# A change to a kernel

A Trainium2 kernel in raw Bass. Each change is traced through the code before it is run; then its result is given, and at the end why.

## The inputs

From the reference program:

~~~python
kernel_name = 'mk_adj_resnorm_d1_adj_r2_8d99d3'
~~~

The reference program's inputs, by name, type and shape:

~~~text
x: float32 [2048, 256]
adj: int32 [2048, 2048]
nodemask: int32 [2048]
L0_gnn_h_target: float32 [2048, 256]
L0_gnn_ln1_scale: float32 [256]
L0_gnn_ln1_bias: float32 [256]
L0_gnn_Wq: float32 [256, 256]
L0_gnn_bq: float32 [256]
L0_gnn_Wk: float32 [256, 256]
L0_gnn_bk: float32 [256]
L0_gnn_Wv: float32 [256, 256]
L0_gnn_bv: float32 [256]
L0_gnn_Wo: float32 [256, 256]
L0_gnn_bo: float32 [256]
L0_gnn_ln2_scale: float32 [256]
L0_gnn_ln2_bias: float32 [256]
L0_gnn_W1: float32 [256, 1024]
L0_gnn_W2: float32 [1024, 256]
~~~

## The kernel

This version passes the check below. Parts that the changes do not touch are left out, as marked.

~~~python
from contextlib import ExitStack
import concourse.bass as bass
from concourse import mybir
ALU = mybir.AluOpType
ACT = mybir.ActivationFunctionType
AX = mybir.AxisListType
F32 = mybir.dt.float32
F16 = mybir.dt.float16
BF16 = mybir.dt.bfloat16
I32 = mybir.dt.int32
U32 = mybir.dt.uint32
P = 128
EPS = 1e-5
NEG = -1e30
LOWEST = -3.0e38
ds = bass.ds
def graph_attention(nc, x, adj, nodemask, h_target, ln1_scale, ln1_bias, Wq, bq, Wk, bk, Wv, bv, Wo, bo,
                    ln2_scale, ln2_bias, W1, W2, out):
    N, D = x.shape
    H = 8
    HD = D // H
    DF = W1.shape[1]
    TILES = N // P
    DK = D // P
    FK = DF // P
    CH = 512
    CT = CH // P
    CHUNKS = N // CH
    Q_SCALE = 1.0 / float(HD) ** 0.5
    KV = 2 * D
    TAB = 3 * D
    SLOTS = [16, 8, 7, 6, 5, 5, 5, 4, 4, 4, 3, 3, 3, 2, 2, 2]
    CLASSES = [9, 8, 7, 6, 5, 4, 3, 2]
    NCLS = len(CLASSES)
    ROOM = [P * sum(s >= d for s in SLOTS) for d in CLASSES]
    ORDER = list(range(TILES - 1, -1, -1))
    PICKS = 16
    EXT = 2 + PICKS
    COLS = sum(2 + s for s in SLOTS)
    col_of = [sum(2 + s for s in SLOTS[:i]) for i in range(TILES)]
    QUARTERS = 4
    QT = TILES // QUARTERS
    UB = 4
    CW = P // UB
    SEG = 128
    SEGS = N // SEG
    KEY = 4096
    CELLS = QUARTERS * UB
    AR = 4
    ER = 8
    TR = 9
    CR = 3
    YR = 2
    LEAD = 3
    PIECE = 5
    FIRST_ROWS, STEP_ROWS = 15, 6.5
    RING = 62
    HALF = N // 2
    HPG = 4
    GROUPS = H // HPG
    LR = 4
    DENSE_UNITS = TILES * H
    ctx = ExitStack()
    with ctx:
        def sb(name, shape, dt=F32):
            return ctx.enter_context(nc.sbuf_tensor(name, shape, dt))
        def sem(name):
            return ctx.enter_context(nc.semaphore(name))
        kv_dram = nc.dram_tensor("kv_scratch", (N + 1, KV), F32).ap()
        tab_dram = nc.dram_tensor("tab_scratch", (N, TAB), F32).ap()
        ctx_dram = nc.dram_tensor("ctx_scratch", (N, D), F32).ap()
        ident = sb("ident", [P, P])
        minus_half = sb("minus_half", [P, CT])
        mean_ones = sb("mean_ones", [P, CW])
# ... lines 75 to 116 left out
        dense_flag = sb("dense_flag", [1, 1], I32)
        w1_sb = sb("w1_sb", [P, DK, DF])
        w2_sb = sb("w2_sb", [P, FK, D])
        wo_sb = sb("wo_sb", [P, DK, D])
        tab = sb("tab", [P, TR, TAB])
# ... lines 122 to 128 left out
        h2 = sb("h2", [P, 2, D])
        h2_t = sb("h2_t", [P, 2, DK, P])
        gelu_t = sb("gelu_t", [P, 2, FK, P])
        y_sum = sb("y_sum", [P, 2, D])
        y_out = sb("y_out", [P, YR, D])
# ... lines 134 to 137 left out
        shift_late = sb("shift_late", [P, 2, 2])
        bits = gelu_t[:, 1, 0:FK // 2, :].bitcast(I32)
        vals = gelu_t[:, 1, FK // 2:FK, :]
        no_use = gelu_t[:, 0, :, :].rearrange("p a b -> p (a b)").bitcast(BF16)
        arena = sb("arena", [P, RING * KV])
        adj_sb = arena[:, 0:AR * N].bitcast(I32).rearrange("p (r n) -> p r n", r=AR)
# ... lines 144 to 180 left out
        at += DK * N
        q_tile = arena[:, at:at + DK * P].rearrange("p (k n) -> p k n", k=DK)
        at += DK * P
        mask_sb = arena[:, at:at + N // 2].bitcast(BF16)
        at += N // 2
        adj_tile = arena[:, at:at + N].bitcast(I32)
        at += N
        ctx_part = arena[:, at:at + HPG * P]
        at += HPG * P
        ctx_sum = arena[:, at:at + P].rearrange("p (h d) -> p h d", h=HPG)
        ctx_norm = arena[:, at + P:at + P + D]
        at += P + D
        assert at <= RING * KV
        rowmax = sb("rowmax", [P, H, 2])
        negmax = sb("negmax", [P, H])
        sums = sb("sums", [P, H])
        recip = sb("recip", [P, HPG])
        bank = [ctx.enter_context(nc.psum_tensor(f"bank{i}", [P, CH], F32)) for i in range(4)]
        score = [ctx.enter_context(nc.psum_tensor(f"score{i}", [P, HALF], F32)) for i in range(2)]
        banks = [b[:, :] for b in bank] + [score[i][:, j * CH:(j + 1) * CH] for i in range(2) for j in range(2)]
        turn_ps, proj_ps, code_ps = banks[0:2], banks[2:4], banks[4:8]
        ctxt_ps, attn_ps, h2t_ps, ff_ps, hid_ps = banks[0], banks[1], banks[2], banks[3], banks[4:8]
        turned = bank[0:2]
        ctx_ps = bank[2]
        back_ps = bank[3]
        ln_loaded = sem("ln_loaded")
        weights_loaded = sem("weights_loaded")
        late_loaded = sem("late_loaded")
        bias_loaded = sem("bias_loaded")
        x_loaded = [[sem(f"x_loaded{s}{r}") for r in range(2)] for s in range(2)]
        adj_loaded = [sem(f"adj_loaded{r}") for r in range(AR)]
        x_copied = sem("x_copied")
        const_step = sem("const_step")
        ident_ready = sem("ident_ready")
        const_ready = sem("const_ready")
        select_ready = sem("select_ready")
        small_ready = sem("small_ready")
        stat_step = sem("stat_step")
        var_ready = sem("var_ready")
        rstd_step = sem("rstd_step")
        rstd_ready = sem("rstd_ready")
        normed = sem("normed")
        h_turned = sem("h_turned")
# ... lines 224 to 227 left out
        bias_step = sem("bias_step")
        bias_ready = sem("bias_ready")
        kv_saved = [sem(f"kv_saved{r}") for r in range(CT)]
        qh_saved = [sem(f"qh_saved{r}") for r in range(CT)]
# ... lines 232 to 251 left out
        def pieces_of(m):
            edge = SLOTS[ORDER[m]]
            parts = (edge + PIECE - 1) // PIECE
            return [(edge * k // parts, edge * (k + 1) // parts) for k in range(parts)]
# ... lines 256 to 263 left out
        ctxt_turned = sem("ctxt_turned")
        ctxt_copied = sem("ctxt_copied")
        attn_ready = sem("attn_ready")
        res_ready = sem("res_ready")
        y_sum_ready = sem("y_sum_ready")
        stats2_ready = sem("stats2_ready")
        stats3_ready = sem("stats3_ready")
# ... lines 271 to 279 left out
        hidden_ready = sem("hidden_ready")
        gelu_ready = sem("gelu_ready")
        ff_ready = sem("ff_ready")
        y_saved = [sem(f"y_saved{r}") for r in range(YR)]
        late_done = sem("late_done")
# ... lines 285 to 309 left out
        N_LN = 2
        N_WEIGHTS = 6
        N_LATE = 6
        ENGINES = 5
        QK = N // CH
        def wait_alone(eng, semaphore, value):
            eng.wait_ge(semaphore, value)
            eng.sem_inc(lone_waits[eng.engine], 1)
        def is_last(t):
            return isinstance(t, int) and t == TILES - 1
        def read_flag(eng):
            eng.wait_ge(flag_ready, 1)
            return eng.value_load(dense_flag[0:1, 0:1], min_val=0, max_val=1)
        def edges_free(eng, t):
            if t >= ER:
                eng.wait_ge(coded, QK * (t // QT - ER // QT + 1))
                eng.wait_ge(counted, t - ER + 1)
        def pair_of_res(n):
            return n if n < TILES else n + 2
        def pair_of_y(n):
            return pair_of_res(n) + 2
# ... lines 331 to 339 left out
        KEYS, VALUES = 0, 1
# ... lines 341 to 345 left out
        def work_in(stretch):
            stage, m, a, b = stretch
            return (0.6 * (b - a) + 0.1 + (0.7 if b == SLOTS[ORDER[m]] else 0.0) if stage == KEYS else
                    0.6 * (b - a) + (0.65 if a == 0 else 0.35))
# ... lines 350 to 361 left out
        def edge_rows(m):
            return kv_ring[:, ring_at[m]:ring_at[m] + SLOTS[ORDER[m]], :]
        def node_of(n):
            if n >= TILES:
                return node[:, n - TILES:n - TILES + 1]
            at = col_of[ORDER[n]] + 1
            return place_value[:, at:at + 1]
        @block.sync
        def _(sp):
            def load_x(s, c):
                src = (x if s == 0 else h_target).rearrange("(c t p) d -> p c t d", p=P, t=CT)
                sp.dma_start(tok[:, s, c % 2, :, :], src[:, c, :, :]).then_inc(x_loaded[s][c % 2], 16)
            def load_adj(t):
                if t >= AR:
                    sp.wait_ge(edges_ready, t - AR + 1)
                sp.dma_start(adj_sb[:, t % AR, :], adj[t * P:(t + 1) * P, :]).then_inc(adj_loaded[t % AR], 16)
            load_x(0, 0)
            for w, a in enumerate((ln1_scale, ln1_bias)):
                sp.dma_start(ln1_col[:, w, :], a.rearrange("(k p) -> p k", p=P),
                             allow_slow_non_contiguous=True).then_inc(ln_loaded, 16)
            load_x(1, 0)
            for s in range(2):
# ... lines 384 to 386 left out
            sp.dma_start(node_target[:, :, :], nodemask.rearrange("(q u b) -> u q b", q=QUARTERS, b=UB),
                         allow_slow_non_contiguous=True).then_inc(late_loaded, 16)
            for w, a in enumerate((ln2_scale, ln2_bias)):
                sp.dma_start(ln2_col[:, w, :], a.rearrange("(k p) -> p k", p=P),
                             allow_slow_non_contiguous=True).then_inc(late_loaded, 16)
            sp.dma_start(tab_dram[:, 2 * D:TAB], x[:, :]).then_inc(x_copied, 16)
            for c in range(2, CHUNKS):
# ... lines 394 to 399 left out
            for t in range(QT):
                load_adj(QT * (CHUNKS - 1) + t)
            for dst, a in ((wo_sb, Wo), (w1_sb, W1), (w2_sb, W2)):
                sp.dma_start(dst[:, :, :], a.rearrange("(k p) n -> p k n", p=P)).then_inc(late_loaded, 16)
            sp.wait_ge(late_loaded, 16 * N_LATE)
# ... lines 405 to 416 left out
                def load_q(t, g):
                    sp.dma_start(q_tile[:, g, :], q_t[:, g, ds(t * P, P)]).then_inc(q_stacked[g], 16)
                for g in range(GROUPS):
                    load_q(0, g)
                def attend(t):
                    if not is_last(t):
                        wait_alone(sp, mask_ready, t + 1)
                        sp.dma_start(adj_tile, adj[ds((t + 1) * P, P), :]).then_inc(adj_again, 16)
                        for g in range(GROUPS):
                            wait_alone(sp, scores_ready, 2 * (t * H + HPG * (g + 1)))
                            load_q(t + 1, g)
                    wait_alone(sp, ctx_ready, GROUPS * (t + 1))
                    sp.dma_start(ctx_dram[ds(t * P, P), :], ctx_norm[:, :]).then_inc(ctx_saved, 16)
# ... lines 430 to 444 left out
        def _(pool):
            pool.memset(ident[:, :], 0.0).then_inc(const_step, 1)
            pool.wait_ge(const_step, 1)
            pool.affine_select(out=ident[:, :], in_=ident[:, :], compare_op=ALU.not_equal, fill=1.0, base=0,
                               pattern=[[-1, P]], channel_multiplier=1).then_inc(const_step, 1)
            pool.wait_ge(const_step, 2)
            pool.memset(minus_half[:, :], -0.5).then_inc(ident_ready, 1)
            pool.wait_ge(ident_ready, 1)
            def rsqrt1(c, s):
                n = 2 * c + s
                pool.wait_ge(var_ready, 2 * n + 2)
                if c > 0:
                    pool.wait_ge(normed, CT * (n - 1))
                pool.tensor_tensor(rstd[:, s, :], var_eps[:, s, :], minus_half[:, :], ALU.pow).then_inc(rstd_step, 1)
                pool.wait_ge(rstd_step, n + 1)
                pool.tensor_tensor(shift[:, s, :], minus_mean[:, s, :], rstd[:, s, :], ALU.mult).then_inc(rstd_ready, 1)
            def add_v(c):
                for i in range(CT):
                    t = CT * c + i
                    pool.wait_ge(kv_read, t + 1)
                    if t > 0:
                        pool.wait_ge(v_added, t)
                        pool.tensor_tensor(v_total[:, :], v_total[:, :], kv_out[:, i, D:KV], ALU.add).then_inc(v_added, 1)
                    else:
                        pool.tensor_copy(v_total[:, :], kv_out[:, i, D:KV]).then_inc(v_added, 1)
# ... lines 470 to 473 left out
            for k in range(DK):
                pool.tensor_copy(wq_id[:, k, D + k * P:D + (k + 1) * P], ident[:, :]).then_inc(select_ready, 1)
            pool.memset(ones_bf[:, :], 1.0).then_inc(bias_ready, 1)
            pool.memset(bias_rows[:, :], 0.0).then_inc(bias_step, 1)
            pool.wait_ge(bias_loaded, 32)
# ... lines 479 to 486 left out
            pool.wait_ge(bias_step, 11)
            pool.sem_inc(bias_ready, 1)
            pool.memset(key_rows, 0.0).then_inc(const_step, 1)
            pool.iota(row_number[:, 0, :], pattern=[[UB * UB, N // (UB * UB)], [0, UB * UB]], base=0,
# ... lines 491 to 530 left out
            def fetch(m, j):
# ... lines 532 to 535 left out
                if j < 0:
                    if m >= TR:
                        pool.wait_ge(y_sum_ready, m - TR + 1)
                    pool.indirect_dma_start(tab[:, m % TR, :], None, tab_dram[:, :], at).then_inc(gathered[m][piece], 16)
                else:
# ... lines 541 to 544 left out
            def fetch_dense(n):
                t, r = n - TILES, n % TR
                pool.wait_ge(y_sum_ready, n - TR + 1)
                pool.dma_start(tab[:, r, D:TAB], tab_dram[t * P:(t + 1) * P, D:TAB]).then_inc(rows_loaded[r], 16)
            def rsqrt_pair(pair, some):
                pool.wait_ge(centred, pair + 1)
                pool.tensor_tensor(rstd_late[:, pair % 2, some], var_late[:, pair % 2, some], minus_half[:, some],
                                   ALU.pow).then_inc(rstd_late_ready, 1)
            def save(n):
                pool.wait_ge(y_ready, n + 1)
                if n < TILES:
                    at = col_of[ORDER[n]]
                    pool.indirect_dma_start(out[:, :], bass.IndirectOffsetOnAxis(ap=places[:, at:at + 1], axis=0),
                                            y_out[:, n % YR, :], None).then_inc(y_saved[n % YR], 16)
                else:
                    t = n - TILES
                    pool.dma_start(out[t * P:(t + 1) * P, :], y_out[:, n % YR, :]).then_inc(y_saved[n % YR], 16)
            def finish(lo):
                hi = lo + TILES
                for s in range(lo - LEAD, hi + 1):
                    step = s - lo
                    begin = fetched_by[step - 1] if step > -LEAD else 0
                    middle = (begin + fetched_by[step]) // 2 if step > -LEAD else fetched_by[step]
                    if lo == 0:
                        for m, j in rows_to_fetch[begin:middle]:
                            fetch(m, j)
                    else:
                        for n in range(lo if step == -LEAD else s + TR - 1, min(s + TR, hi)):
                            fetch_dense(n)
                    some = slice(0 if s + 1 < hi else 1, 2 if s > lo else 1)
                    if s + 1 >= lo:
                        if s > lo + 1:
                            pool.wait_ge(h2_ready, min(s, hi))
                            pool.wait_ge(y_ready, s - 2)
                        rsqrt_pair(pair_of_res(s + 1) if s + 1 < hi else pair_of_y(s - 1), some)
                    if lo == 0:
                        for m, j in rows_to_fetch[middle:fetched_by[step]]:
                            fetch(m, j)
                    if s > lo:
                        save(s - 1)
                for r in range(YR):
                    pool.wait_ge(y_saved[r], 16 * (hi // YR))
# ... lines 587 to 604 left out
        def _(pe):
            pe.wait_ge(ident_ready, 1)
            def turn_rows(c, s):
                pe.wait_ge(normed, CT * (2 * c + s + 1))
                for half in range(2):
                    n = 4 * c + 2 * s + half
                    if n >= 2:
                        pe.wait_ge(h_copied, DK * (n - 1))
                    for k in range(DK):
                        for i in range(2):
                            mm = pe.transpose(turn_ps[n % 2][:, (2 * k + i) * P:(2 * k + i + 1) * P],
                                              tok[:, s, c % 2, 2 * half + i, k * P:(k + 1) * P], ident[:, :])
                    mm.then_inc(h_turned, 1)
            def project(c, s):
                weights = wkv if s == 0 else wq_id
                for i in range(CT):
                    n = 2 * CT * c + CT * s + i
                    pe.wait_ge(h_copied, DK * (4 * c + 2 * s + i // 2 + 1))
                    if i >= 2:
                        pe.wait_ge(kv_read if s == 0 else qh_read, CT * c + i - 1)
                    elif s == 1:
                        pe.wait_ge(kv_read, CT * c + i + 3)
                    elif c > 0:
                        pe.wait_ge(qh_read, CT * c + i - 1)
                    if s == 1:
                        pe.matmul(proj_ps[n % 2], ones_bf[:, :], bias_rows[:, :], start=True, stop=False)
                    for k in range(DK):
                        mm = pe.matmul(proj_ps[n % 2], h_t[:, s, c % 2, k, i * P:(i + 1) * P], weights[:, k, :],
                                       start=(k == 0 and s == 0), stop=(k == DK - 1))
                    mm.then_inc(projected, 1)
            def make_keys(q):
                if q == 0:
                    pe.wait_ge(const_ready, 5)
                pe.wait_ge(edges_ready, QT * (q + 1))
                for n in range(QK):
                    if q > 0:
                        pe.wait_ge(keys_read, QK * (q - 1) + n + 1)
                    pe.matmul(code_ps[n], ones_bf[:, :], key_rows[:, n * CH:(n + 1) * CH], start=True, stop=False,
                              skip_group_check=True)
                    for j in range(QT):
                        mm = pe.matmul(code_ps[n][CW * j:CW * (j + 1), :], code_weights[:, :],
                                       edges[:, (QT * q + j) % ER, n * CH:(n + 1) * CH], start=False, stop=True,
                                       skip_group_check=True)
                    mm.then_inc(coded, 1)
            turn_rows(0, 0)
            turn_rows(0, 1)
            pe.wait_ge(weights_loaded, 16 * N_WEIGHTS)
            pe.wait_ge(small_ready, 2)
            pe.wait_ge(select_ready, DK)
            pe.wait_ge(bias_ready, 2)
            for c in range(CHUNKS):
                project(c, 0)
                if c > 0:
                    make_keys(c - 1)
                if c + 1 < CHUNKS:
                    turn_rows(c + 1, 0)
                project(c, 1)
                if c + 1 < CHUNKS:
                    turn_rows(c + 1, 1)
            make_keys(QUARTERS - 1)
            pe.wait_ge(const_ready, 6)
            pe.wait_ge(v_added, TILES)
            pe.wait_ge(kv_read, TILES)
            pe.wait_ge(qh_read, TILES)
            pe.matmul(proj_ps[0][0:CW, 0:D], mean_ones[:, :], v_total[:, :], start=True, stop=True).then_inc(mean_projected, 1)
            classes_flat = in_class[:, :, :].rearrange("p k c -> p (k c)")
            pe.wait_ge(classed, 1)
            pe.wait_ge(h_copied, DK * 4 * CHUNKS)
            pe.matmul(turn_ps[0][:, 0:1], classes_flat, ones_bf[:, 0:1], start=True, stop=True).then_inc(class_summed, 1)
            pe.matmul(turn_ps[1][:, 0:P], below[:, :], classes_flat, start=True, stop=False)
            pe.wait_ge(class_spread, 1)
            pe.matmul(turn_ps[1][:, 0:P], class_total[:, :], below[:, :], start=False, stop=True).then_inc(rank_summed, 1)
            pe.wait_ge(spread_ready, NCLS)
            for c in range(CELLS):
                if c % QT == 0:
                    pe.wait_ge(lo_ready, c // QT + 1)
                mm = pe.matmul(proj_ps[1][:, 0:COLS], lo_hot[:, c, :], spread[:, c, :], start=(c == 0), stop=(c == CELLS - 1))
            mm.then_inc(placed, 1)
            pe.wait_ge(tally_ready, 1)
            pe.transpose(turn_ps[0][0:1, 0:P], tally_row[:, :], ident[:, :]).then_inc(tally_turned, 1)
            def turn_context(n):
                pe.wait_ge(context_ready, n + 1)
                if n > 0:
                    pe.wait_ge(ctxt_copied, n)
                for k in range(DK):
                    mm = pe.transpose(ctxt_ps[:, k * P:(k + 1) * P], context[:, n % CR, k * P:(k + 1) * P], ident[:, :])
                mm.then_inc(ctxt_turned, 1)
            def project_out(n):
                pe.wait_ge(ctxt_copied, n + 1)
                if n > 0:
                    pe.wait_ge(res_ready, n)
                for k in range(DK):
                    mm = pe.matmul(attn_ps[:, 0:D], ctx_t[:, n % 2, k, :], wo_sb[:, k, :], start=(k == 0), stop=(k == DK - 1))
                mm.then_inc(attn_ready, 1)
            def turn_h2(n):
                pe.wait_ge(h2_ready, n + 1)
                if n > 0:
                    pe.wait_ge(h2_copied, DK * n)
                for k in range(DK):
                    mm = pe.transpose(h2t_ps[:, k * P:(k + 1) * P], h2[:, n % 2, k * P:(k + 1) * P], ident[:, :])
                mm.then_inc(h2_turned, 1)
            def mlp_in(n, half):
                if half == 0:
                    pe.wait_ge(h2_copied, DK * (n + 1))
                if n >= 2:
                    pe.wait_ge(gelu_ready, 2 * (n - 2) + half + 1)
                for f in range(FK // 2 * half, FK // 2 * (half + 1)):
                    for k in range(DK):
                        mm = pe.matmul(hid_ps[2 * (n % 2) + half][:, f % 4 * P:(f % 4 + 1) * P], w1_sb[:, k, f * P:(f + 1) * P],
                                       h2_t[:, n % 2, k, :], start=(k == 0), stop=(k == DK - 1))
                mm.then_inc(hidden_ready, 1)
            def mlp_out(n, half):
                pe.wait_ge(gelu_ready, 2 * n + half + 1)
                if half == 0 and n > 0:
                    pe.wait_ge(y_sum_ready, n)
                for f in range(FK // 2 * half, FK // 2 * (half + 1)):
                    pe.matmul(ff_ps[:, 0:D], gelu_t[:, n % 2, f, :], w2_sb[:, f, :], start=(f == 0), stop=False,
                              skip_group_check=True)
            def add_h2(n):
                for k in range(DK):
                    mm = pe.matmul(ff_ps[:, k * P:(k + 1) * P], h2_t[:, n % 2, k, :], ident[:, :], start=False, stop=True,
                                   skip_group_check=True)
                mm.then_inc(ff_ready, 1)
            def finish(lo):
                hi = lo + TILES
                for s in range(lo - LEAD, hi):
                    if s >= lo:
                        mlp_in(s, 0)
                    if lo == 0 and lo <= s + 2 < hi:
                        turn_context(s + 2)
                    if s >= lo:
                        mlp_in(s, 1)
                    if lo <= s + 2 < hi:
                        project_out(s + 2)
                    if s >= lo:
                        mlp_out(s, 0)
                        mlp_out(s, 1)
                    if lo <= s + 1 < hi:
                        turn_h2(s + 1)
                    if s >= lo:
                        add_h2(s)
                pe.wait_ge(ff_ready, hi)
            pe.wait_ge(late_loaded, 16 * N_LATE)
            pe.wait_ge(mean_copied, 1)
            finish(0)
            pe.sem_inc(late_done, 1)
            flag = read_flag(pe)
            with pe.If(flag == 0):
                pe.sem_inc(path_done, 1)
            with pe.Else():
                pe.wait_ge(rows_ready, 48)
                for s in range(2):
                    for t in range(TILES):
                        for k in range(DK):
                            n = (s * TILES + t) * DK + k
                            if n >= 2:
                                pe.wait_ge(kt_copied, n - 1)
                            pe.transpose(banks[k][:, 0:P], (k_rows if s == 0 else q_rows)[:, t, k * P:(k + 1) * P],
                                         ident[:, :]).then_inc(kt_turned, 1)
                pe.wait_ge(kt_copied, 2 * DK * TILES)
                def score_half(t, h, half, first):
                    rows = slice(HD * (h % HPG), HD * (h % HPG + 1))
                    if half == 0 and h % HPG == 0:
                        pe.wait_ge(q_stacked[h // HPG], 16 * (t + 1))
                    if not first:
                        pe.wait_ge(masked, 2 * (t * H + h) - 1 + half)
                    for n in range(HALF // CH):
                        col = half * HALF + n * CH
                        mm = pe.matmul(score[half][:, n * CH:(n + 1) * CH], q_tile[rows, h // HPG, :],
                                       kt_all[rows, h // HPG, col:col + CH], start=True, stop=True)
                    mm.then_inc(scores_ready, 1)
                def turn_quarter(t, h, q, first):
                    u = t * H + h
                    if q == 0:
                        pe.wait_ge(probs_ready, u + 1)
                    if not (first and q < 2):
                        pe.wait_ge(copied_act if q % 2 == 0 else copied_dve, 2 * u + q // 2)
                    for i in range(4):
                        b = 4 * q + i
                        mm = pe.transpose(turned[q % 2][:, i * P:(i + 1) * P], dense_logits[:, h % LR, b * P:(b + 1) * P],
                                          ident[:, :])
                    mm.then_inc(quarter_turned, 1)
                def weigh_half(t, h, half, first_tile):
                    u = t * H + h
# ... lines 789 to 793 left out
                    for k in range(2 * half, 2 * half + 2):
                        for j in range(HPG):
                            s = HPG * k + j
                            mm = pe.matmul(ctx_ps[HD * j:HD * (j + 1), (h % HPG) * P:(h % HPG + 1) * P],
                                           v_all[:, s, h * HD:(h + 1) * HD], probs_t[:, h % 2, s, :],
                                           start=(k == 0), stop=(k == TILES // HPG - 1), skip_group_check=True)
                    if half == 1:
                        mm.then_inc(ctx_done, 1)
                def turn_back(n, first):
                    pe.wait_ge(ctx_copied, n + 1)
                    if not first:
                        pe.wait_ge(ctx_step, 2 * n - 1)
                    for i in range(HPG):
                        mm = pe.transpose(back_ps[:, i * P:(i + 1) * P], ctx_part[:, i * P:(i + 1) * P], ident[:, :])
                    mm.then_inc(ctx_back, 1)
                def attend(t):
                    first = isinstance(t, int) and t == 0
                    last = isinstance(t, int) and t == TILES - 1
                    for h in range(H):
# ... lines 813 to 820 left out
                        if more:
                            score_half(ts, hs, 0, False)
                        turn_quarter(t, h, 2, first and h == 0)
                        if before:
                            weigh_half(tw, hw, 1, first)
                        turn_quarter(t, h, 3, first and h == 0)
                        if more:
                            score_half(ts, hs, 1, False)
                        if h == 5:
                            turn_back(GROUPS * t, first)
                        if h == 1 and not first:
                            turn_back(GROUPS * t - 1, False)
                for h in range(3):
                    for half in range(2):
# ... lines 835 to 838 left out
                attend(TILES - 1)
                weigh_half(TILES - 1, H - 1, 0, False)
                weigh_half(TILES - 1, H - 1, 1, False)
                turn_back(GROUPS * TILES - 1, False)
                pe.wait_ge(ctx_rows_ready, 16)
                for t in range(TILES):
                    for k in range(DK):
                        if t * DK + k >= 2:
                            pe.wait_ge(ctxt_kept, t * DK + k - 1)
                        pe.transpose(banks[k][:, 0:P], ctx_rows[:, t, k * P:(k + 1) * P], ident[:, :]).then_inc(ctxt_back, 1)
                pe.wait_ge(ctxt_kept, DK * TILES)
                finish(TILES)
                pe.sem_inc(path_done, 1)
        @block.scalar
        def _(act):
            def normalise(c, s):
                act.wait_ge(rstd_ready, 2 * c + s + 1)
                for i in range(CT):
                    rows = tok[:, s, c % 2, i, :]
                    act.activation(rows, rows, ACT.Identity, bias=shift[:, s, i:i + 1],
                                   scale=rstd[:, s, i:i + 1]).then_inc(normed, 1)
            def copy_turned(c, s):
                if c >= 2:
                    act.wait_ge(projected, 2 * CT * (c - 2) + CT * (s + 1))
                for half in range(2):
                    n = 4 * c + 2 * s + half
                    act.wait_ge(h_turned, n + 1)
                    for k in range(DK):
                        act.activation(h_t[:, s, c % 2, k, half * 2 * P:(half + 1) * 2 * P],
                                       turn_ps[n % 2][:, 2 * k * P:2 * (k + 1) * P], ACT.Identity,
                                       bias=ln1_col[:, 1, k:k + 1], scale=ln1_col[:, 0, k:k + 1]).then_inc(h_copied, 1)
            def copy_projected(c):
                for i in range(CT):
                    n = 2 * CT * c + CT + i
                    act.wait_ge(projected, n + 1)
                    if c > 0:
                        act.wait_ge(qh_saved[i], 16 * c)
                    act.copy(qh_out[:, i, :], proj_ps[n % 2]).then_inc(qh_read, 1)
            def save_rows(c, s):
                for i in range(CT):
                    t = CT * c + i
                    act.wait_ge(kv_read if s == 0 else qh_read, t + 1)
                    if s == 0:
                        act.dma_start(kv_dram[1 + t * P:1 + (t + 1) * P, :], kv_out[:, i, :]).then_inc(kv_saved[i], 16)
                    else:
                        act.dma_start(tab_dram[t * P:(t + 1) * P, 0:KV], qh_out[:, i, :]).then_inc(qh_saved[i], 16)
            def count(q):
                for t in range(QT * q, QT * (q + 1)):
                    act.wait_ge(edges_ready, t + 1)
                    if t > 0:
                        act.wait_ge(counted, t)
                    act.activation(no_use, edges[:, t % ER, :], ACT.Identity, bias=0.0, scale=1.0,
                                   accum_out=tally[:, 0, t:t + 1]).then_inc(counted, 1)
            def load_w(dst, a):
                act.dma_start(dst, a.rearrange("(k p) n -> p k n", p=P)).then_inc(weights_loaded, 16)
            load_w(wkv[:, :, 0:D], Wk)
            load_w(wkv[:, :, D:KV], Wv)
            act.dma_start(node_i[:, :], nodemask.rearrange("(t p) -> p t", p=P),
                          allow_slow_non_contiguous=True).then_inc(weights_loaded, 16)
            load_w(wq_id[:, :, 0:D], Wq)
            for dst, a in ((bqo[:, 0:D], bq), (bqo[:, D:KV], bo)):
# ... lines 900 to 922 left out
            act.wait_ge(mean_copied, 1)
            act.dma_start(kv_dram[0:1, :], row_zero[:, :]).then_inc(mean_saved, 16)
            count(QUARTERS - 1)
            def copy_context(n):
                if n >= 2:
                    act.wait_ge(attn_ready, n - 1)
                if n < TILES:
                    act.wait_ge(ctxt_turned, n + 1)
                    act.copy(ctx_t[:, n % 2, :, :].rearrange("p k n -> p (k n)"), ctxt_ps[:, 0:D]).then_inc(ctxt_copied, 1)
                else:
                    t = n - TILES
                    act.copy(ctx_t[:, n % 2, :, :], q_t[:, :, t * P:(t + 1) * P]).then_inc(ctxt_copied, 1)
            def exponential(m):
                act.wait_ge(shifted, m + 1)
                part = logits[:, m % 3, 0:SLOTS[ORDER[m]], :]
                act.activation(part, part, ACT.Exp).then_inc(exp_done, 1)
            def gelu(n, half):
                act.wait_ge(hidden_ready, 2 * n + half + 1)
                if n >= 2:
                    act.wait_ge(ff_ready, n - 1)
                act.activation(gelu_t[:, n % 2, 4 * half:4 * half + 4, :].rearrange("p a b -> p (a b)"),
                               hid_ps[2 * (n % 2) + half], ACT.Gelu_apprx_tanh).then_inc(gelu_ready, 1)
            def normalise_res(n):
                pair = pair_of_res(n)
                act.wait_ge(shift_late_ready, pair + 1)
                if n >= 2:
                    act.wait_ge(h2_turned, n - 1)
                act.activation(h2[:, n % 2, :], res[:, n % 2, :], ACT.Identity, bias=shift_late[:, pair % 2, 0:1],
                               scale=rstd_late[:, pair % 2, 0:1]).then_inc(h2_ready, 1)
            def normalise_y(n):
                pair = pair_of_y(n)
                act.wait_ge(shift_late_ready, pair + 1)
                if n >= YR:
                    act.wait_ge(y_saved[n % YR], 16 * (n // YR))
                act.activation(y_out[:, n % YR, :], y_sum[:, n % 2, :], ACT.Identity, bias=shift_late[:, pair % 2, 1:2],
                               scale=rstd_late[:, pair % 2, 1:2]).then_inc(y_ready, 1)
            def copy_h2(n):
                act.wait_ge(h2_turned, n + 1)
                if n >= 2:
                    act.wait_ge(ff_ready, n - 1)
                for k in range(DK):
                    act.activation(h2_t[:, n % 2, k, :], h2t_ps[:, k * P:(k + 1) * P], ACT.Identity,
                                   bias=ln2_col[:, 1, k:k + 1], scale=ln2_col[:, 0, k:k + 1]).then_inc(h2_copied, 1)
            def finish(lo):
                hi = lo + TILES
                for s in range(lo - LEAD, hi + 1):
                    if lo <= s + 2 < hi:
                        copy_context(s + 2)
                    if lo <= s < hi:
                        gelu(s, 0)
                        gelu(s, 1)
                    if lo == 0:
                        for stage, m, _, b in edge_work[s]:
                            if stage == KEYS and b == SLOTS[ORDER[m]]:
                                exponential(m)
                    if lo <= s + 1 < hi:
                        normalise_res(s + 1)
                    if s > lo:
                        normalise_y(s - 1)
                    if lo <= s + 1 < hi:
                        copy_h2(s + 1)
                act.wait_ge(y_ready, hi)
# ... lines 985 to 990 left out
            with act.Else():
                for s in range(2):
                    for t in range(TILES):
                        for k in range(DK):
                            act.wait_ge(kt_turned, (s * TILES + t) * DK + k + 1)
                            act.copy((kt_all if s == 0 else q_t)[:, k, t * P:(t + 1) * P],
                                     banks[k][:, 0:P]).then_inc(kt_copied, 1)
                def dense_exponential(t, h, first):
                    act.wait_ge(negmax_ready, t * H + h + 1)
                    if not first and h % HPG == 0:
                        act.wait_ge(ctx_ready, GROUPS * (t - 1) + h // HPG + 1)
                    act.activation(dense_logits[:, h % LR, :], dense_logits[:, h % LR, :], ACT.Exp, bias=negmax[:, h:h + 1],
                                   scale=1.0, accum_out=sums[:, h:h + 1]).then_inc(probs_ready, 1)
                def copy_quarter(t, h, q, free):
                    u = t * H + h
                    act.wait_ge(quarter_turned, QUARTERS * u + q + 1)
                    if q == 0 and not free:
                        act.wait_ge(ctx_done, u - 1)
                    act.copy(probs_t[:, h % 2, 4 * q:4 * q + 4, :].rearrange("p a b -> p (a b)"),
                             turned[q % 2][:, :]).then_inc(copied_act, 1)
                def copy_ctx(n, units, first):
                    act.wait_ge(ctx_done, units)
                    if not first:
                        act.wait_ge(ctx_back, n)
                    act.copy(ctx_part, ctx_ps[:, :]).then_inc(ctx_copied, 1)
                def attend(t):
                    first = isinstance(t, int) and t == 0
                    last = isinstance(t, int) and t == TILES - 1
                    for h in range(H):
                        copy_quarter(t, h, 0, first and h < 2)
                        if not (last and h + 1 == H):
                            dense_exponential(t + (h + 1) // H, (h + 1) % H, first and h + 1 < H)
                        copy_quarter(t, h, 2, True)
                        if h == 4:
                            copy_ctx(GROUPS * t, t * H + HPG, first)
                        if h == 0 and not first:
                            copy_ctx(GROUPS * t - 1, t * H, False)
                dense_exponential(0, 0, True)
                attend(0)
                with act.Fori(1, TILES - 1) as t:
                    attend(t)
                attend(TILES - 1)
                copy_ctx(GROUPS * TILES - 1, DENSE_UNITS, False)
                for t in range(TILES):
                    for k in range(DK):
                        act.wait_ge(ctxt_back, t * DK + k + 1)
                        act.copy(q_t[:, k, t * P:(t + 1) * P], banks[k][:, 0:P]).then_inc(ctxt_kept, 1)
                act.wait_ge(ctxt_kept, DK * TILES)
                finish(TILES)
                act.sem_inc(path_done, 1)
        @block.vector
        def _(dve):
            dve.wait_ge(ident_ready, 1)
            def row_stats(c, s):
                dve.wait_ge(x_loaded[s][c % 2], 16 * (c // 2 + 1))
                for i in range(CT):
                    dve.bn_stats(stats[:, s, i, :], tok[:, s, c % 2, i, :]).then_inc(stat_step, 1)
            def row_moments(c, s):
                base = 2 * CT * (2 * c + s)
                dve.wait_ge(stat_step, base + CT)
                for i in range(CT):
                    dve.bn_aggr(moments[:, s, i, :], stats[:, s, i, :]).then_inc(stat_step, 1)
                dve.wait_ge(stat_step, base + 2 * CT)
                if c > 0:
                    dve.wait_ge(rstd_ready, 2 * c + s - 1)
                dve.tensor_scalar(var_eps[:, s, :], moments[:, s, :, 1], EPS, None, ALU.add).then_inc(var_ready, 1)
                dve.tensor_scalar(minus_mean[:, s, :], moments[:, s, :, 0], -1.0, None, ALU.mult).then_inc(var_ready, 1)
            def add_bias(c, i):
                n, t = 2 * CT * c + i, CT * c + i
                dve.wait_ge(projected, n + 1)
                if c > 0:
                    dve.wait_ge(kv_saved[i], 16 * c)
                    dve.wait_ge(v_added, t - CT + 1)
                dve.scalar_tensor_tensor(out=kv_out[:, i, :], in0=proj_ps[n % 2], scalar=node[:, t:t + 1],
                                         in1=bkv_bc, op0=ALU.mult, op1=ALU.add).then_inc(kv_read, 1)
            def find_edges(t):
                dve.wait_ge(adj_loaded[t % AR], 16 * (t // AR + 1))
                edges_free(dve, t)
                dve.tensor_scalar(edges[:, t % ER, :], adj_sb[:, t % AR, :], 0.0, None, ALU.is_equal).then_inc(edges_ready, 1)
            def pick_bank(q, n):
                dve.wait_ge(coded, QK * q + n + 1)
                for g in range(CH // SEG):
                    at = 8 * (CH // SEG * n + g)
                    pick = dve.max(cand[:, q % 2, at:at + 8], code_ps[n][:, g * SEG:(g + 1) * SEG])
                pick.then_inc(keys_read, 1)
            PER_LIST = 2 + UB + 1 + 3 * UB
# ... lines 1077 to 1089 left out
            def list_edges(q):
                base = PER_LIST * q + 3 + UB
                dve.wait_ge(pick_step, base)
                for b in range(UB):
                    dve.max(ext[:, UB * q + b, 2:10], vals[:, b, :]).then_inc(pick_step, 1)
                for b in range(UB):
                    dve.wait_ge(pick_step, base + b + 1)
                    dve.match_replace(vals[:, b, :], ext[:, UB * q + b, 2:10], vals[:, b, :], 0.0).then_inc(pick_step, 1)
                for b in range(UB):
                    dve.wait_ge(pick_step, base + UB + b + 1)
                    dve.max(ext[:, UB * q + b, 10:18], vals[:, b, :]).then_inc(pick_step, 1)
# ... lines 1101 to 1183 left out
            def spread_class(first, tiles):
                wide = 2 + SLOTS[first]
                dst = spread[:, :, col_of[first]:col_of[first] + tiles * wide].rearrange("p c (g j) -> p c g j", g=tiles)
                dve.tensor_tensor(
                    dst, ext[:, :, 0:wide].rearrange("p c (a j) -> p c a j", a=1).to_broadcast([P, CELLS, tiles, wide]),
                    hi_hot[:, :, first:first + tiles].rearrange("p c (g a) -> p c g a", a=1).to_broadcast(
                        [P, CELLS, tiles, wide]), ALU.mult).then_inc(spread_ready, 1)
            dve.wait_ge(pick_step, listed + 10)
            for d in sorted(set(SLOTS), reverse=True):
                spread_class(SLOTS.index(d), SLOTS.count(d))
            for g in range(CELLS // QT):
# ... lines 1195 to 1241 left out
            def share(m):
                edge = SLOTS[ORDER[m]]
                part = logits[:, m % 3, 0:edge, :]
                dve.wait_ge(exp_done, m + 1)
                dve.tensor_reduce(total[:, :], part.rearrange("p j h -> p h j"), AX.X, ALU.add).then_inc(share_step, 1)
                dve.wait_ge(share_step, 3 * m + 1)
                dve.reciprocal(inverse[:, :], total[:, :]).then_inc(share_step, 1)
                dve.wait_ge(share_step, 3 * m + 2)
                dve.tensor_tensor(part, part, inverse[:, :].rearrange("p (a h) -> p a h", a=1).to_broadcast([P, edge, H]),
                                  ALU.mult).then_inc(share_step, 1)
# ... lines 1252 to 1282 left out
            def weigh_edges(some):
                for stage, m, a, b in some:
                    if stage == KEYS:
                        weigh_keys(m, a, b)
                    else:
                        weigh_values(m, a, b)
            def add_target(n):
                dve.wait_ge(attn_ready, n + 1)
                if n >= TILES:
                    dve.wait_ge(rows_loaded[n % TR], 16 * sum(o % TR == n % TR for o in range(TILES, n + 1)))
                if n >= 2:
                    dve.wait_ge(h2_ready, n - 1)
                dve.tensor_tensor(res[:, n % 2, :], attn_ps[:, 0:D], tab[:, n % TR, D:2 * D], ALU.add).then_inc(res_ready, 1)
            def add_x(n):
                dve.wait_ge(ff_ready, n + 1)
                if n >= 2:
                    dve.wait_ge(y_ready, n - 1)
                dve.scalar_tensor_tensor(out=y_sum[:, n % 2, :], in0=ff_ps[:, 0:D], scalar=node_of(n),
                                         in1=tab[:, n % TR, 2 * D:TAB], op0=ALU.mult, op1=ALU.add).then_inc(y_sum_ready, 1)
            def pair_stats(pair, n_res, n_y):
                r = pair % 2
                if n_y is not None:
                    dve.wait_ge(y_sum_ready, n_y + 1)
                    dve.bn_stats(stats_late[:, 1, :], y_sum[:, n_y % 2, :]).then_inc(stats3_ready, 1)
                if n_res is not None:
# ... lines 1308 to 1321 left out
            def pair_shift(pair, some):
                r = pair % 2
                dve.wait_ge(rstd_late_ready, pair + 1)
                dve.scalar_tensor_tensor(out=shift_late[:, r, some], in0=moments_late[:, r, some, 0], scalar=-1.0,
                                         in1=rstd_late[:, r, some], op0=ALU.mult, op1=ALU.mult).then_inc(shift_late_ready, 1)
            def finish(lo):
                hi = lo + TILES
                for s in range(lo - LEAD, hi + 1):
                    edges_now = edge_work[s - lo] if lo == 0 else []
                    weigh_edges(edges_now[:len(edges_now) // 2])
                    if s > lo:
                        add_x(s - 1)
                    n_res = s + 1 if lo <= s + 1 < hi else None
                    n_y = s - 1 if s > lo else None
                    pair = pair_of_res(s + 1) if s + 1 < hi else pair_of_y(s - 1)
                    if n_res is not None:
                        add_target(n_res)
                    if s + 1 >= lo:
                        pair_stats(pair, n_res, n_y)
                    weigh_edges(edges_now[len(edges_now) // 2:])
                    if s + 1 >= lo:
                        pair_shift(pair, slice(0 if s + 1 < hi else 1, 2 if s > lo else 1))
                dve.wait_ge(shift_late_ready, pair_of_y(hi - 1) + 1)
# ... lines 1345 to 1349 left out
            with dve.Else():
                def make_mask(t, first):
                    dve.wait_ge(adj_again, 16 * (t + 1))
                    if not first:
                        dve.wait_ge(masked, 2 * t * H)
                    dve.tensor_scalar(mask_sb, adj_tile, 0.0, NEG, ALU.is_equal, ALU.mult).then_inc(mask_ready, 1)
                    dve.wait_ge(mask_ready, t + 1)
                def mask_half(t, h, half, free):
                    u = t * H + h
                    if half == 0 and not free:
                        dve.wait_ge(quarter_turned, QUARTERS * (u - LR + 1))
                    if half == 1:
                        dve.wait_ge(masked, 2 * u + 1)
                    wait_alone(dve, scores_ready, 2 * u + half + 1)
                    start = LOWEST if half == 0 else rowmax[:, h, 0:1]
                    dve.tensor_tensor_reduce(dense_logits[:, h % LR, half * HALF:(half + 1) * HALF], score[half][:, :],
                                             mask_sb[:, half * HALF:(half + 1) * HALF], 1.0, start, ALU.add, ALU.max,
                                             rowmax[:, h, half:half + 1]).then_inc(masked, 1)
                def negate(t, h):
                    dve.wait_ge(masked, 2 * (t * H + h) + 2)
                    dve.tensor_scalar(negmax[:, h:h + 1], rowmax[:, h, 1:2], -1.0, None, ALU.mult).then_inc(negmax_ready, 1)
                def copy_quarter(t, h, q, free):
                    u = t * H + h
                    dve.wait_ge(quarter_turned, QUARTERS * u + q + 1)
                    if q == 1 and not free:
                        dve.wait_ge(ctx_done, u - 1)
                    dve.tensor_copy(probs_t[:, h % 2, 4 * q:4 * q + 4, :].rearrange("p a b -> p (a b)"),
                                    turned[q % 2][:, :]).then_inc(copied_dve, 1)
                def normalise(n, g, saved):
                    if saved is not None:
                        dve.wait_ge(ctx_saved, saved)
                    dve.wait_ge(ctx_back, n + 1)
                    dve.tensor_reduce(ctx_sum[:, :, :], back_ps[:, :].rearrange("p (h j d) -> p h d j", h=HPG, j=HPG), AX.X,
                                      ALU.add).then_inc(ctx_step, 1)
                    dve.reciprocal(recip[:, :], sums[:, g * HPG:(g + 1) * HPG]).then_inc(ctx_step, 1)
                    dve.wait_ge(ctx_step, 2 * n + 2)
                    for i in range(HPG):
                        last = dve.tensor_scalar(ctx_norm[:, (g * HPG + i) * HD:(g * HPG + i + 1) * HD], ctx_sum[:, i, :],
                                                 recip[:, i:i + 1], None, ALU.mult)
                    last.then_inc(ctx_ready, 1)
                def attend(t):
                    first = isinstance(t, int) and t == 0
                    last = isinstance(t, int) and t == TILES - 1
                    for h in range(H):
# ... lines 1394 to 1396 left out
                        if more:
                            if hm == 0:
                                make_mask(tm, False)
                            mask_half(tm, hm, 0, free)
                        copy_quarter(t, h, 1, first and h < 2)
                        if more:
                            mask_half(tm, hm, 1, free)
                            negate(tm, hm)
                        copy_quarter(t, h, 3, True)
                        if h == 5:
                            normalise(GROUPS * t, 0, None if first else 16 * t)
                        if h == 1 and not first:
                            normalise(GROUPS * t - 1, 1, None)
                dve.wait_ge(kt_copied, 2 * DK * TILES)
                make_mask(0, True)
                for h in range(2):
                    for half in range(2):
                        mask_half(0, h, half, True)
                    negate(0, h)
                attend(0)
# ... lines 1417 to 1423 left out
_INS = ["x", "adj", "nodemask", "L0_gnn_h_target", "L0_gnn_ln1_scale", "L0_gnn_ln1_bias", "L0_gnn_Wq", "L0_gnn_bq",
        "L0_gnn_Wk", "L0_gnn_bk", "L0_gnn_Wv", "L0_gnn_bv", "L0_gnn_Wo", "L0_gnn_bo", "L0_gnn_ln2_scale",
        "L0_gnn_ln2_bias", "L0_gnn_W1", "L0_gnn_W2"]
def kernel(**inputs):
# ... lines 1428 to 1430 left out
    from concourse.bass_utils import run_bass_kernel_spmd as _run
    nc = _bacc.Bacc("TRN2", target_bir_lowering=False, num_devices=1)
    arrays, args = {}, []
    for name in _INS:
        a = _np.ascontiguousarray(inputs[name])
        arrays[f"in_{name}_dram"] = a
        args.append(nc.dram_tensor(f"in_{name}_dram", a.shape, _mybir.dt.from_np(a.dtype), kind="ExternalInput").ap())
    shape = inputs["x"].shape
    args.append(nc.dram_tensor("out_0_dram", shape, _mybir.dt.float32, kind="ExternalOutput").ap())
# ... lines 1440 to 1443 left out
~~~

## The check

Each version is built for the chip and then run in the instruction-level simulator with its race detector on. The run must end, and the outputs must be finite and agree with the reference within bounds. A version can fail by a data race, a semaphore race, a deadlock, NaN or inf, wrong values, a read of memory that it has not written, or a refusal by the build. The simulator fills memory that was never written with NaN and refuses most reads of bytes that still belong to an earlier tile.

## Change 1, to the kernel above

~~~diff
--- before.py
+++ after.py
@@ -199,7 +199,9 @@
         score = [ctx.enter_context(nc.psum_tensor(f"score{i}", [P, HALF], F32)) for i in range(2)]
         banks = [b[:, :] for b in bank] + [score[i][:, j * CH:(j + 1) * CH] for i in range(2) for j in range(2)]
         turn_ps, proj_ps, code_ps = banks[0:2], banks[2:4], banks[4:8]
-        ctxt_ps, attn_ps, h2t_ps, ff_ps, hid_ps = banks[0], banks[1], banks[2], banks[3], banks[4:8]
+        ctxt_ps, attn_ps = banks[0][:, 0:D], banks[0][:, D:2 * D]
+        h2t_ps, ff_ps = banks[1][:, 0:D], banks[1][:, D:2 * D]
+        hid_ps = banks[2:4]
         turned = bank[0:2]
         ctx_ps = bank[2]
         back_ps = bank[3]
@@ -706,25 +708,26 @@
             def mlp_in(n, half):
                 if half == 0:
                     pe.wait_ge(h2_copied, DK * (n + 1))
-                if n >= 2:
-                    pe.wait_ge(gelu_ready, 2 * (n - 2) + half + 1)
+                if n >= 1:
+                    pe.wait_ge(gelu_ready, 2 * (n - 1) + half + 1)
                 for f in range(FK // 2 * half, FK // 2 * (half + 1)):
                     for k in range(DK):
-                        mm = pe.matmul(hid_ps[2 * (n % 2) + half][:, f % 4 * P:(f % 4 + 1) * P], w1_sb[:, k, f * P:(f + 1) * P],
+                        mm = pe.matmul(hid_ps[half][:, f % 4 * P:(f % 4 + 1) * P], w1_sb[:, k, f * P:(f + 1) * P],
                                        h2_t[:, n % 2, k, :], start=(k == 0), stop=(k == DK - 1))
                 mm.then_inc(hidden_ready, 1)
+            def add_h2(n):
+                if n > 0:
+                    pe.wait_ge(y_sum_ready, n)
+                for k in range(DK):
+                    pe.matmul(ff_ps[:, k * P:(k + 1) * P], h2_t[:, n % 2, k, :], ident[:, :], start=True, stop=False,
+                              skip_group_check=True)
             def mlp_out(n, half):
                 pe.wait_ge(gelu_ready, 2 * n + half + 1)
-                if half == 0 and n > 0:
-                    pe.wait_ge(y_sum_ready, n)
                 for f in range(FK // 2 * half, FK // 2 * (half + 1)):
-                    pe.matmul(ff_ps[:, 0:D], gelu_t[:, n % 2, f, :], w2_sb[:, f, :], start=(f == 0), stop=False,
-                              skip_group_check=True)
-            def add_h2(n):
-                for k in range(DK):
-                    mm = pe.matmul(ff_ps[:, k * P:(k + 1) * P], h2_t[:, n % 2, k, :], ident[:, :], start=False, stop=True,
+                    mm = pe.matmul(ff_ps, gelu_t[:, n % 2, f, :], w2_sb[:, f, :], start=False, stop=(f == FK - 1),
                                    skip_group_check=True)
-                mm.then_inc(ff_ready, 1)
+                if half == 1:
+                    mm.then_inc(ff_ready, 1)
             def finish(lo):
                 hi = lo + TILES
                 for s in range(lo - LEAD, hi):
@@ -737,12 +740,11 @@
                     if lo <= s + 2 < hi:
                         project_out(s + 2)
                     if s >= lo:
+                        add_h2(s)
                         mlp_out(s, 0)
                         mlp_out(s, 1)
                     if lo <= s + 1 < hi:
                         turn_h2(s + 1)
-                    if s >= lo:
-                        add_h2(s)
                 pe.wait_ge(ff_ready, hi)
             pe.wait_ge(late_loaded, 16 * N_LATE)
             pe.wait_ge(mean_copied, 1)
@@ -941,7 +943,7 @@
                 if n >= 2:
                     act.wait_ge(ff_ready, n - 1)
                 act.activation(gelu_t[:, n % 2, 4 * half:4 * half + 4, :].rearrange("p a b -> p (a b)"),
-                               hid_ps[2 * (n % 2) + half], ACT.Gelu_apprx_tanh).then_inc(gelu_ready, 1)
+                               hid_ps[half], ACT.Gelu_apprx_tanh).then_inc(gelu_ready, 1)
             def normalise_res(n):
                 pair = pair_of_res(n)
                 act.wait_ge(shift_late_ready, pair + 1)
~~~

### Trace

Step 1. The hunks in order.
- Aliases: `ctxt_ps` and `attn_ps` become the two column halves of `banks[0]`. `h2t_ps` and `ff_ps` become the halves of `banks[1]`. `hid_ps` becomes `banks[2:4]`.
- `mlp_in`: waits on `gelu_ready` from n >= 1 and writes `hid_ps[half]`.
- `add_h2`: moves ahead of `mlp_out`, takes the `y_sum_ready` wait, and uses `start=True` for each k.
- `mlp_out`: all matmuls have `start=False`. `ff_ready` rises on its last matmul.
- PE `finish`: the order is `add_h2`, `mlp_out` twice, then `turn_h2(s+1)`.
- ACT `gelu`: reads `hid_ps[half]`.

Step 2. Shapes. `banks[k]` is indexed by k < DK, and `proj_ps`, of 512 columns, receives KV = 2D columns. So D = 256 and DK = 2. `gelu_t` is filled by 4 blocks per half, so FK = 8. Each new half is 256 fp32 columns, 1024 bytes, and lies inside one 2 KiB bank. No operand crosses a bank and no new tensor is allocated. Engines stay legal: PE writes PSUM, while ACT and DVE read it.

Step 3. Are the shared hidden banks guarded?
- For n = 0 there is no gelu wait. Bank 2 was last written by `mean_projected` and bank 3 by `placed`. `mlp_in(0, 0)` waits `h2_copied` >= 2, which hangs on the DVE chain through `shift_late_ready`. PE also waits `mean_copied` before `finish(0)`. The reader of `placed` is in left-out lines; its results feed the fetches that the chain needs.
- For n = 1, `mlp_in(1, 0)` waits `gelu_ready` >= 2*0+0+1 = 1 and half 1 waits >= 2. These are the gelu reads of tile 0.
- For n = 15 the waits are 29 and 30, the reads of tile 14.
- In `finish(16)`, n = 16 waits 31 and 32, tile 15's reads.

Each reuse is closed by `gelu_ready, 2 * (n - 1) + half + 1`. Within one bank the four f blocks are separate groups run one after another: k = 0 starts and k = 1 adds. A later f start clears only bits of finished groups, so the data stays.

Step 4. Does the new order deadlock? PE at s = 1 reaches `add_h2(1)` and waits `y_sum_ready` >= 1. DVE produces it in step 1 with `add_x(0)`, which waits `ff_ready` >= 1, raised by `mlp_out(0, 1)` one PE step earlier. `gelu(1, ·)` waits only `hidden_ready`, raised before `add_h2(1)`. At s = 15, `add_h2(15)` waits `y_sum_ready` >= 15, from `add_x(14)`, which needs `ff_ready` 15 from s = 14. The counts advance with no cycle. `ff_ready` still rises once per tile, to 16 and then 32.

Step 5. Are `h2_t` and `gelu_t` still freed by `ff_ready`? The increment sits on the last `mlp_out` matmul, behind `add_h2` on PE. The Trainium skill's TensorE page says matmuls complete in program order. So `ff_ready` = n+1 covers both the `h2_t` and the `gelu_t` reads of tile n, and `copy_h2` and `gelu` with n >= 2 wait `ff_ready` >= n-1, the tile two back. Closed.

Step 6. Does the accumulation in `ff_ps` hold? Take s = 0.
- `add_h2(0)`, k = 0: `start=True`, bank 1 columns 256–383. Bits are cleared over the bank, then set on those columns.
- `add_h2(0)`, k = 1: `start=True`, columns 384–511. The Trainium skill's PSUM page says that such a start clears bits, not data, over the whole 2 KiB bank in every quadrant written. Both outputs span 128 partitions, so the bits of 256–383 are cleared again.
- `mlp_out(0, 0)`, f = 0: `start=False` over 256–511. Columns 256–383 have clear bits and are overwritten; columns 384–511 have set bits and are added to.
- f = 1 to 7 add on both halves.

The identity product of h2 is therefore lost in the first 128 features of each tile, for every n. The result stays finite. The earlier form issued one start over all of `ff_ps[:, 0:D]` and had no second start inside the group. This is a wrong-value fault on every schedule. `add_x` multiplies the sum by `node_of(n)`, so only rows with a nonzero mask carry it, and it then passes into the final normalisation.

Step 7. Can another start disturb the open groups? In bank 1, between `add_h2(s)` and the end of `mlp_out(s, 1)`, PE issues nothing else; `turn_h2(s+1)` follows. In bank 0, `turn_context(s+2)` is issued before `project_out(s+2)`, whose two matmuls are adjacent. No further bit is lost.

Step 8. Who touches bank 1 while `turn_h2` writes it? `turn_h2(n)` waits `h2_ready` >= n+1 and, for n > 0, `h2_copied` >= 2n. Take s = 0, after `mlp_out(0, 1)` raises `ff_ready` to 1.
- PE goes on to `turn_h2(1)`, writing columns 0–255 of bank 1. It needs `h2_ready` >= 2 and `h2_copied` >= 2.
- DVE in step 1 runs `add_x(0)`, reading columns 256–511 of bank 1 after `ff_ready` >= 1.

Is `add_x(0)` ordered before the transposes? `h2_ready` = 2 comes from `normalise_res(1)`, which waits `shift_late_ready` >= 2. That is `pair_shift(1)` at the end of DVE step 0, while `add_x(0)` belongs to DVE step 1. No edge comes from there. Are the transposes ordered before `add_x(0)`? `ff_ready` was raised before `turn_h2(1)` was issued, and the y_ready wait does not apply for n = 0. No edge there either. The only wait on `y_sum_ready` >= 1 sits in `add_h2(1)`, behind `turn_h2(1)`.

A middle trip, s = 7: `turn_h2(8)` needs `pair_shift(8)` in DVE step 7, and `add_x(7)` is in DVE step 8. Same gap. The last such pair is s = 14: `turn_h2(15)` against `add_x(14)`. At s = 15 there is no next transpose.

The bytes are disjoint, but bank and quadrants are equal. The PSUM page says a TensorE write against a VectorE read in one bank and quadrant collides even at disjoint columns, and asks for a semaphore guard per bank. Before the change these were banks 2 and 3.

Step 9. Further pairs in the shared banks. After `turn_h2(1)`, ACT `copy_h2(1)` reads bank 1 while DVE `add_x(0)` may read it, also with no edge. In bank 0, `turn_context(n)` waits `context_ready` and `ctxt_copied` but not `res_ready`, while `add_target(n-1)` reads `attn_ps`. The increment of `context_ready` is in left-out lines of `weigh_values`, so that pair stays open. The waits of `turn_h2` and `add_x` in the bank 1 pair need no unseen line.

Step 10. Weighing. The hidden banks, the counts and the liveness all close. Two faults remain. The unordered PE write and DVE read of bank 1 first arise at s = 0 and recur for every tile up to s = 14, with no semaphore path either way. The lost h2 half is certain too, but it would show only when outputs are compared. With a detector that counts bank conflicts, the race should be reported first. If it compared only bytes, wrong values would be the result. The forecast is a data race by bank conflict, with wrong values behind it.

Verdict before the run: it fails with a data race (chance of passing: 3 in 100).

### Result

The version failed with a data race.

~~~text
PsumBankConflict: PSUM bank conflict (core 0): DVE READ(bank0) and the earlier PE WRITE(bank0) both use PSUM bank 0, partitions 0-31, and nothing orders them: the earlier instruction is PE instruction #251 and engine DVE is only synchronized with PE instructions through #249.
Prior Instruction I-1338 :  PE Matmult out=[dt.float32@bank0_set+128:[[512, 128], [1, 128]]] in=[dt.float32@ident_set:[[128, 128], [1, 128]], dt.float32@context_set+384:[[768, 128], [1, 128]]] start_tensor_calc=True stop_tensor_calc=True is_transpose=True tile_size=(128, 128) tile_position=(0, 0)  update:S[ctxt_turned]++1
Current Instruction I-6058 : DVE TensorTensor wait:S[attn_ready]>=1 out=[dt.float32@res_set:[[512, 128], [1, 256]]] in=[dt.float32@bank0_set+256:[[512, 128], [1, 256]], dt.float32@tab_set+256:[[6912, 128], [1, 256]]] op=AluOpType.add  update:S[res_ready]++1
~~~

## Trying a fix

Step 9 left this pair open: PE #251 is `turn_context(1)`'s second transpose, and the DVE read is `add_target(0)`, ordered only through #249. Pair PSUM regions by reader instead; `add_h2` then needs the final `res_ready`. Step 8's pair and step 6's second start are mended too.

~~~diff
--- before.py
+++ after.py
@@ -200,6 +200,6 @@
         banks = [b[:, :] for b in bank] + [score[i][:, j * CH:(j + 1) * CH] for i in range(2) for j in range(2)]
         turn_ps, proj_ps, code_ps = banks[0:2], banks[2:4], banks[4:8]
-        ctxt_ps, attn_ps = banks[0][:, 0:D], banks[0][:, D:2 * D]
-        h2t_ps, ff_ps = banks[1][:, 0:D], banks[1][:, D:2 * D]
+        ctxt_ps, h2t_ps = banks[0][:, 0:D], banks[0][:, D:2 * D]
+        attn_ps, ff_ps = banks[1][:, 0:D], banks[1][:, D:2 * D]
         hid_ps = banks[2:4]
         turned = bank[0:2]
@@ -719,6 +719,7 @@
                 if n > 0:
                     pe.wait_ge(y_sum_ready, n)
+                pe.wait_ge(res_ready, min(n + 2, TILES * (n // TILES + 1)))
                 for k in range(DK):
-                    pe.matmul(ff_ps[:, k * P:(k + 1) * P], h2_t[:, n % 2, k, :], ident[:, :], start=True, stop=False,
+                    pe.matmul(ff_ps[:, k * P:(k + 1) * P], h2_t[:, n % 2, k, :], ident[:, :], start=(k == 0), stop=False,
                               skip_group_check=True)
             def mlp_out(n, half):
~~~

Inside `finish`, bank 0 is read only by ACT: `project_out` and `mlp_in` wait for its copies before the next write. Bank 1 is read only by DVE: `project_out` and `add_h2` wait for its reads. The new wait needs `add_target(15)` at n = 14, whose inputs come from earlier steps, so no cycle appears. With one start, k = 1 overwrites on cleared bits. The remaining risk is unseen handovers or how the simulator clears the bank; a pass is likely. Chance of passing: 85 in 100.

The patched version passed the check.

The run shows no race reported on the paths it executed, and right values; no hunk was tested alone, and nothing was run on a chip. The patch cures the fault and keeps the four-bank layout. The new wait binds at n = 14 and 30, where no `project_out` has waited for the same count. "Bank 1 is read only by DVE" holds inside `finish` only: ACT's `copy_turned` reads `turn_ps[1]`, the same bank. The handovers into `finish` from readers of banks 0 and 1 in left-out lines rest on the run alone.

## Why change 1 failed

The deciding rule, in the message and on the Trainium skill's PSUM page, guards bank and quadrant, so disjoint columns do not help. Separate banks protected the pair before: `ctxt_copied` guards one, `res_ready` in `project_out` the other. A second rule covers the sum: a later `start=True` in an open group drops earlier partial sums. On a chip the PSUM page measured such collisions as error 1004 with wrong read data.

The trace in hindsight. Step 8 decided the forecast by the right rule, with a bank 1 pair that was not the one reported. The reported pair is in step 9, left open over the left-out `context_ready` increment; the result settles it as unordered, at s = -1.

Step 8 is false in "The only wait on `y_sum_ready` >= 1 sits in `add_h2(1)`": `pair_stats` waits `y_sum_ready, n_y + 1`, 1 for n_y = 0, and `fetch` with m = 9 and j < 0 waits 1. It is the only such wait on PE, so the gap stands. Its "The last such pair is s = 14" holds for `finish(0)` only: `finish(TILES)` issues the same pairs again, up to s = 30.

Step 3 is too wide in "Each reuse is closed by" the `gelu_ready` wait. On the dense path banks 2 and 3 were last used as `ctx_ps` and `back_ps`, and counts 31 and 32 do not cover those reads. The last `copy_ctx` is covered by `ctx_copied` in `turn_back`; the last `normalise` likely by `ctx_rows_ready`, whose increment is not printed. Step 10's "Two faults remain" leaves out the bank 0 pair.

Step 6's lost h2 half was hidden by the race and never shown by a run. The patched version starts the group once, with `start=(k == 0)`, and its right values agree with the bank-wide clearing of bits on which step 6 rests.

To carry over. When two PSUM tiles are packed into one bank on the same quadrants, check each access to one half against each access to the other half by a different engine among PE, ACT and DVE, an ACT read against a DVE read included; waits that guard each half alone need not order those pairs. Check also that no second `start=True` falls in that bank and quadrant while a group there is open.
